# A change to a kernel

A Trainium2 kernel in raw Bass. Each change is traced through the code before it is run; then its result is given, and at the end why.

## The inputs

From the reference program:

~~~python
kernel_name = 'mk_adj_resnorm_d1_adj_r2_415db8'
_drawn_inputs = setup_inputs
def setup_inputs(seed: int=0):
    np.random.seed(seed)
    _w = jnp.asarray
    def _rec_inputs():
        import jax
        import jax.numpy as jnp
        _gk = jax.random.key(seed)
        x = -0.001547 + 1.001 * jax.random.normal(jax.random.fold_in(_gk, 1), (512, 128), jnp.float32)
        _a = jax.random.bernoulli(jax.random.fold_in(_gk, 2), 0.03125, (512, 512))
        adj = _a.astype(jnp.int32)
        return (x, adj)
    x, adj = _rec_inputs()
    def _L0_gnn_setup():
        import jax, jax.numpy as jnp
        import numpy as np
        BT, BN, D, H = (512, 512, 128, 8)
        DH = D // H
        key = jax.random.key(seed)
        ks = jax.random.split(key, 16)
        s = 1.0 / np.sqrt(D)
        return {'h_target': jax.random.normal(ks[0], (BT, D), jnp.float32), 'h_neigh': jax.random.normal(ks[1], (BN, D), jnp.float32), 'adjacency': jax.random.randint(ks[2], (BT, BN), 0, 2, jnp.int32), 'edge_types': jax.random.randint(ks[3], (BT, BN), 0, 2, jnp.int32), 'Wq': jax.random.normal(ks[4], (D, D), jnp.float32) * s, 'bq': jnp.zeros((D,), jnp.float32), 'Wk': jax.random.normal(ks[5], (D, D), jnp.float32) * s, 'bk': jnp.zeros((D,), jnp.float32), 'Wv': jax.random.normal(ks[6], (D, D), jnp.float32) * s, 'bv': jnp.zeros((D,), jnp.float32), 'Wo': jax.random.normal(ks[7], (D, D), jnp.float32) * s, 'bo': jnp.zeros((D,), jnp.float32), 'E': jax.random.normal(ks[8], (2, D), jnp.float32)}
    _L0_gnn_all = _L0_gnn_setup()
    _L0_gnn_in = {k: v for k, v in _L0_gnn_all.items() if k in ('h_neigh', 'Wq', 'bq', 'Wk', 'bk', 'Wv', 'bv', 'Wo', 'bo', 'E')}
    del _L0_gnn_all
    return {'x': x, 'adj': adj, 'L0_gnn_h_neigh': _L0_gnn_in['h_neigh'], 'L0_gnn_Wq': _L0_gnn_in['Wq'], 'L0_gnn_bq': _L0_gnn_in['bq'], 'L0_gnn_Wk': _L0_gnn_in['Wk'], 'L0_gnn_bk': _L0_gnn_in['bk'], 'L0_gnn_Wv': _L0_gnn_in['Wv'], 'L0_gnn_bv': _L0_gnn_in['bv'], 'L0_gnn_Wo': _L0_gnn_in['Wo'], 'L0_gnn_bo': _L0_gnn_in['bo'], 'L0_gnn_E': _L0_gnn_in['E']}
def setup_inputs(seed=0):
    import zlib
    import numpy as np
    out = dict(_drawn_inputs(seed))
    spreads = {'L0_gnn_bq': (0.0, 0.454),
     'L0_gnn_bk': (0.0, 0.8),
     'L0_gnn_bv': (0.0, 0.1),
     'L0_gnn_bo': (0.0, 0.1)}
    factors = {}
    for name, (base, spread) in spreads.items():
        noise = np.random.default_rng([zlib.crc32(name.encode()), seed]).standard_normal(out[name].shape)
        drawn = base * np.exp(spread * noise) if base else spread * noise
        out[name] = jnp.asarray(drawn.astype(out[name].dtype))
    for name, factor in factors.items():
        out[name] = (out[name] * factor).astype(out[name].dtype)
    return out
~~~

## The kernel

This version passes the check below. Lines that stand in the diff are not repeated here, as marked.

~~~python
from contextlib import ExitStack
import numpy as np
import concourse.bass as bass
from concourse import mybir
F32 = mybir.dt.float32
BF16 = mybir.dt.bfloat16
I32 = mybir.dt.int32
ALU = mybir.AluOpType
ACT = mybir.ActivationFunctionType
P = 128
BT = BN = 512
D = 128
H = 8
DH = D // H
NT = BN // P
QUAD = 4
STRIP = P // QUAD
MACROS = 2 * BT // P
SCALE = 1.0 / DH ** 0.5
BIG = float(2.0 ** 100)
# ... lines 21 to 33 stand in the diff
def pool_done(m):
    return sum(len(heads) for heads in POOL_HEADS[:m + 1])
def attention_kernel(nc, kin, qin, vin, x, bv, bo, adj, adj_t, out):
    with ExitStack() as ctx:
        def sb(name, shape, dt=F32):
            return ctx.enter_context(nc.sbuf_tensor(name, shape, dt))
        def psum(name, shape, dt=F32):
# ... lines 41 to 50 stand in the diff
        x_sb = sb("x_sb", [P, BT // P, D])
        bv_sb = sb("bv_sb", [P, D])
        bo_sb = sb("bo_sb", [P, D])
        adj_sb = sb("adj_sb", [P, BT // P, BN], I32)
        adj_t_sb = sb("adj_t_sb", [P, NT, BT], I32)
        mask_max = sb("mask_max", [P, BT // P, BN], BF16)
        mask_t = sb("mask_t", [P, NT, BT], BF16)
        msg = sb("msg", [P, BN])
        k_sb = sb("k_sb", [P, 2, BN])
        q_sb = sb("q_sb", [P, 2, BT])
        qs = sb("qs", [P, MACROS, P])
        minus = sb("minus", [P, 1])
        k_less = sb("k_less", [P, 2])
        k_bias = sb("k_bias", [P, 2])
        v_sb = sb("v_sb", [P, NT, D])
        v_ones = sb("v_ones", [P, NT, H, STRIP])
        ident = sb("ident", [P, P], BF16)
        ident32 = sb("ident32", [P, P])
        zeros = sb("zeros", [P, BN], BF16)
        one = sb("one", [P, 1])
        masked = sb("masked", [P, QUAD, BN], BF16)
        peak = sb("peak", [P, 2, P])
        probs = sb("probs", [P, MACROS, QUAD, NT, P])
        o_sb = sb("o_sb", [P, MACROS, P])
        r_denom = sb("r_denom", [P, MACROS, QUAD])
        o_norm = sb("o_norm", [P, BT // P, H, DH])
        o_back = sb("o_back", [P, BT // P, P])
        xb = sb("xb", [P, BT // P, D])
        res = sb("res", [P, BT // P, D])
        stats = sb("stats", [P, BT // P, 6])
        mean_var = sb("mean_var", [P, BT // P, 2])
        eps = sb("eps", [P, 1])
        guard = sb("guard", [P, 1])
        std = sb("std", [P, BT // P, 1])
        rstd = sb("rstd", [P, BT // P, 1])
        y_sb = sb("y_sb", [P, BT // P, D])
        kin_in = [sem(f"kin_in{i}") for i in range(2)]
        qin_in = [sem(f"qin_in{i}") for i in range(2)]
        vin_in, x_in, bv_in, bo_in = sem("vin_in"), sem("x_in"), sem("bv_in"), sem("bo_in")
        adj_in = [sem(f"adj_in{i}") for i in range(BT // P)]
        adj_t_in = [sem(f"adj_t_in{i}") for i in range(2)]
        zeroed, consts_ready, ones_ready = sem("zeroed"), sem("consts_ready"), sem("ones_ready")
        zeros_ready, tables_loaded, eps_ready = sem("zeros_ready"), sem("tables_loaded"), sem("eps_ready")
        set_up, guard_ready, peak_zeroed = sem("set_up"), sem("guard_ready"), sem("peak_zeroed")
        less_ready, bias_ready = sem("less_ready"), sem("bias_ready")
        e_proj, k_proj, q_proj, v_proj = sem("e_proj"), sem("k_proj"), sem("q_proj"), sem("v_proj")
        k_act, k_dve, q_act = sem("k_act"), sem("k_dve"), sem("q_act")
        msg_ready, v_copied, v_ready, xb_ready = sem("msg_ready"), sem("v_copied"), sem("v_ready"), sem("xb_ready")
        mask0_ready, mask_ready, mask_t_ready = sem("mask0_ready"), sem("mask_ready"), sem("mask_t_ready")
        unit_scored = [sem(f"unit_scored{g}") for g in range(QUAD)]
        unit_maxed = [sem(f"unit_maxed{g}") for g in range(QUAD)]
        peak_turned, shifted = sem("peak_turned"), sem("shifted")
        scored = [sem(f"scored{g}") for g in range(QUAD)]
        exped, pool_masked = sem("exped"), sem("pool_masked")
        summed, o_copied = sem("summed"), sem("o_copied")
        o_turned, inverted, o_ready = sem("o_turned"), sem("inverted"), sem("o_ready")
        back_turned, back_ready = sem("back_turned"), sem("back_ready")
        projected, res_ready = sem("projected"), sem("res_ready")
        stats_ready, aggregated = sem("stats_ready"), sem("aggregated")
        std_ready, rstd_ready = sem("std_ready"), sem("rstd_ready")
        y_ready, y_out = sem("y_ready"), sem("y_out")
        h_t = kin_sb[:, KH:KH + BN]
        e_1 = kin_sb[:, KE + 1:KE + 2]
        x_t = qin_sb[:, QX:QX + BT]
        w_k = [kin_sb[:, KW0:KW0 + P], kin_sb[:, KW1:KW1 + P]]
        w_q = [qin_sb[:, QW + P * q:QW + P * (q + 1)] for q in range(2)]
        def strip(g):
            return slice(STRIP * g, STRIP * (g + 1))
        def head(g):
# ... lines 120 to 132 stand in the diff
            return slice(PARTS[part].start, PARTS[part].stop)
        block = ctx.enter_context(nc.Block())
        @block.sync
        def _(sp):
            sp.dma_start(qin_sb[:, 0:QX + P], qin[:, 0:QX + P]).then_inc(qin_in[0], 16)
            adj_v = adj.rearrange("(i p) n -> p i n", p=P)
            adj_t_v = adj_t.rearrange("(t p) b -> p t b", p=P)
            def load_adj(i):
                sp.dma_start(adj_sb[:, i, :], adj_v[:, i, :]).then_inc(adj_in[i], 16)
            def load_adj_t(half):
                bs = slice(2 * P * half, 2 * P * (half + 1))
                sp.dma_start(adj_t_sb[:, :, bs], adj_t_v[:, :, bs]).then_inc(adj_t_in[half], 16)
            load_adj(0)
            sp.dma_start(vin_sb[:], vin).then_inc(vin_in, 16)
            load_adj_t(0)
            load_adj(1)
            load_adj(2)
            load_adj_t(1)
            load_adj(3)
            sp.dma_start(x_sb[:], x.rearrange("(i p) d -> p i d", p=P)).then_inc(x_in, 16)
            sp.dma_start(bo_sb[:], bo.partition_broadcast(P)).then_inc(bo_in, 16)
            out_v = out.rearrange("(i p) d -> p i d", p=P)
            for n in range(len(PARTS)):
                sp.wait_ge(y_ready, PARTS[n].stop)
                sp.dma_start(out_v[:, tiles_of(n), :], y_sb[:, tiles_of(n), :]).then_inc(y_out, 16)
            sp.wait_ge(y_out, 16 * len(PARTS))
        @block.gpsimd
        def _(pool):
            nc.gpsimd.memset(ident32[:], 0.0).then_inc(zeroed, 1)
            nc.gpsimd.memset(ident[:], 0.0).then_inc(zeroed, 1)
            pool.wait_ge(zeroed, 2)
            for to in (ident32, ident):
                nc.gpsimd.affine_select(out=to[:], in_=to[:], compare_op=ALU.not_equal, fill=1.0,
                                        base=0, pattern=[[-1, P]], channel_multiplier=1).then_inc(consts_ready, 1)
            nc.gpsimd.memset(v_ones[:, :, :, DH:STRIP], 1.0).then_inc(ones_ready, 1)
            pool.wait_ge(bv_in, 16)
            pool.wait_ge(v_copied, 1)
            nc.gpsimd.tensor_tensor(v_ones[:, :, :, 0:DH], v_sb[:].rearrange("p t (h d) -> p t h d", h=H),
                                    bv_sb[:].rearrange("p (o h d) -> p o h d", o=1, h=H)
                                            .broadcast_to([P, NT, H, DH]),
# ... lines 173 to 179 stand in the diff
                for g in POOL_HEADS[m]:
                    mask_probs(m, g)
            pool.wait_ge(x_in, 16)
            pool.wait_ge(bo_in, 16)
            for i in range(BT // P):
                nc.gpsimd.tensor_tensor(xb[:, i, :], x_sb[:, i, :], bo_sb[:], ALU.add).then_inc(xb_ready, 1)
        @block.scalar
        def _(act):
            act.dma_start(kin_sb[:, 0:KW1], kin[:, 0:KW1]).then_inc(kin_in[0], 16)
            act.dma_start(kin_sb[:, KW1:KIN], kin[:, KW1:KIN]).then_inc(kin_in[1], 16)
            act.dma_start(qin_sb[:, QX + P:QIN], qin[:, QX + P:QIN]).then_inc(qin_in[1], 16)
# ... lines 191 to 196 stand in the diff
                return qin_sb[:, QB + q:QB + q + 1]
            def mask_for_max(i):
# ... lines 199 to 208 stand in the diff
                nc.scalar.activation(probs[:, m, g, :, :], score_bank(m, g)[:].rearrange("p (t b) -> p t b", t=NT),
# ... lines 210 to 216 stand in the diff
            nc.scalar.activation(k_sb[:, 0, 0:2 * P], ps_s[0][:, 0:2 * P], ACT.Identity,
                                 bias=k_bias[:, 0:1]).then_inc(k_act, 1)
            act.wait_ge(q_proj, 1)
            nc.scalar.activation(q_sb[:, 0, 0:P], ps_s[2][:, 0:P], ACT.Identity, bias=q_bias(0)).then_inc(q_act, 1)
            act.wait_ge(k_proj, 3)
# ... lines 222 to 273 stand in the diff
            nc.vector.memset(eps[:], EPS).then_inc(eps_ready, 1)
            nc.vector.memset(guard[:], TINY).then_inc(set_up, 1)
            nc.vector.memset(minus[:], 1.0).then_inc(set_up, 1)
            nc.vector.memset(peak[:], 0.0).then_inc(peak_zeroed, 1)
            dve.wait_ge(set_up, 2)
            for g in range(QUAD):
                nc.vector.memset(guard[head(g), :], 0.0).then_inc(guard_ready, 1)
            for g in range(QUAD):
                nc.vector.memset(minus[head(g), :], 0.0).then_inc(set_up, 1)
            dve.wait_ge(kin_in[0], 16)
            dve.wait_ge(set_up, 2 + QUAD)
            nc.vector.tensor_scalar(k_less[:], kin_sb[:, KB:KB + 2], minus[:], None, ALU.subtract).then_inc(less_ready, 1)
            def bias_of_k(q):
                dve.wait_ge(e_proj, q + 1)
                nc.vector.tensor_tensor(k_bias[:, q:q + 1], ps_o[:, q:q + 1], k_less[:, q:q + 1],
                                        ALU.add).then_inc(bias_ready, 1)
            dve.wait_ge(less_ready, 1)
            bias_of_k(0)
            dve.wait_ge(adj_in[0], 16)
            nc.vector.tensor_scalar(mask_max[:, 0, :], adj_sb[:, 0, :], 0.0, -BIG,
                                    ALU.is_equal, ALU.mult).then_inc(mask0_ready, 1)
            dve.wait_ge(bias_ready, 1)
            dve.wait_ge(k_proj, 2)
            nc.vector.tensor_scalar(k_sb[:, 0, 2 * P:4 * P], ps_s[1][:, 0:2 * P], k_bias[:, 0:1], None,
                                    ALU.add).then_inc(k_dve, 1)
            bias_of_k(1)
            def unit_max(m, g):
                if m % 2 == 0 and g == 0:
                    if m == 0:
                        dve.wait_ge(mask0_ready, 1)
                        dve.wait_ge(peak_zeroed, 1)
                    else:
                        dve.wait_ge(mask_ready, m // 2)
                dve.wait_ge(unit_scored[g], m + 1)
# ... lines 308 to 314 stand in the diff
                dve.wait_ge(peak_turned, m + 1)
                nc.vector.tensor_tensor(qs[:, m, :], o_turn, q_sb[:, m % 2, tile(m // 2)], ALU.add).then_inc(shifted, 1)
# ... lines 317 to 335 stand in the diff
                nc.vector.tensor_tensor(out_, turned[:, :, :, 0:DH],
# ... lines 337 to 346 stand in the diff
                nc.vector.tensor_scalar(o_sb[:, m, :], sum_of(m), guard[:], None, ALU.add).then_inc(o_copied, 1)
            def residual(part):
# ... lines 349 to 355 stand in the diff
                for i in PARTS[part]:
                    nc.vector.bn_stats(stats[:, i, :], res[:, i, :]).then_inc(stats_ready, 1)
                for i in PARTS[part]:
                    dve.wait_ge(stats_ready, i + 1)
                    nc.vector.bn_aggr(mean_var[:, i, :], stats[:, i, :]).then_inc(aggregated, 1)
            def finish(part):
                ts = tiles_of(part)
                dve.wait_ge(std_ready, part + 1)
                nc.vector.reciprocal(rstd[:, ts, :], std[:, ts, :]).then_inc(rstd_ready, 1)
                dve.wait_ge(rstd_ready, part + 1)
# ... lines 366 to 386 stand in the diff
            pe.wait_ge(zeros_ready, 1)
            for _ in range(WARM):
                nc.tensor.matmul(ps_u[0][:], zeros[:, 0:P], zeros[:], start=True, stop=True)
            def project_e(q):
                nc.tensor.matmul(ps_o[:, q:q + 1], w_k[q], e_1, start=True, stop=True).then_inc(e_proj, 1)
            def project_k(q, to, cols):
                nc.tensor.matmul(to, w_k[q], h_t[:, cols], start=True, stop=True).then_inc(k_proj, 1)
            def project_q(q, to, cols):
                nc.tensor.matmul(to, w_q[q], x_t[:, cols], start=True, stop=True).then_inc(q_proj, 1)
# ... lines 396 to 426 stand in the diff
                for g in heads:
                    if by_pool(m, g):
                        bank_free(m, g)
                for t in range(NT):
                    for g in heads:
                        last = nc.tensor.matmul(score_bank(m, g)[:, tile(t)], k_sb[strip(g), q, tile(t)],
                                                qs[strip(g), m, :], start=by_pool(m, g), stop=True,
                                                skip_group_check=True)
                        if t == NT - 1:
# ... lines 436 to 451 stand in the diff
                                                probs[:, m, g, t, :], start=(t == 0), stop=(t == NT - 1))
                last.then_inc(summed, 1)
            pe.wait_ge(kin_in[0], 16)
            project_e(0)
            project_k(0, ps_s[0][:, 0:2 * P], slice(0, 2 * P))
            project_k(0, ps_s[1][:, 0:2 * P], slice(2 * P, 4 * P))
            pe.wait_ge(qin_in[0], 16)
            project_q(0, ps_s[2][:, 0:P], slice(0, P))
            pe.wait_ge(kin_in[1], 16)
            pe.wait_ge(bias_ready, 1)
            project_e(1)
# ... lines 463 to 544 stand in the diff
    import concourse.bacc as bacc
    from concourse.bass_utils import run_bass_kernel_spmd
    x, adj = np.asarray(x), np.asarray(adj)
    def strips(a):
        a = a.reshape(*a.shape[:-1], 2, QUAD, DH)
        return np.pad(a, [(0, 0)] * (a.ndim - 1) + [(0, STRIP - DH)]).reshape(*a.shape[:-3], 2, P)
    w_k, w_q = strips(np.asarray(L0_gnn_Wk).T), strips(np.asarray(L0_gnn_Wq).T)
    arrays = {
        "kin": np.concatenate([w_k[:, 0], strips(np.asarray(L0_gnn_bk)).T, np.asarray(L0_gnn_E).T,
                               np.asarray(L0_gnn_h_neigh).T, w_k[:, 1]], axis=1),
        "qin": np.concatenate([w_q[:, 0], w_q[:, 1], strips(np.asarray(L0_gnn_bq)).T, x.T], axis=1),
        "vin": np.concatenate([np.asarray(L0_gnn_Wv).T, np.asarray(L0_gnn_Wo).T], axis=1),
        "x": x,
        "bv": np.asarray(L0_gnn_bv),
        "bo": np.asarray(L0_gnn_bo),
        "adj": adj,
        "adj_t": adj.T,
    }
    arrays = {name: np.ascontiguousarray(a) for name, a in arrays.items()}
    nc = bacc.Bacc("TRN2", target_bir_lowering=False, num_devices=1)
    args = [nc.dram_tensor(name, a.shape, mybir.dt.from_np(a.dtype), kind="ExternalInput").ap()
            for name, a in arrays.items()]
    out = nc.dram_tensor("out", (BT, D), F32, kind="ExternalOutput").ap()
    attention_kernel(nc, *args, out)
    result = run_bass_kernel_spmd(nc, [arrays], core_ids=[0])
    return result.results[0]["out"]
~~~

## The check

Each version is built for the chip and then run in the instruction-level simulator with its race detector on. The run must end, and the outputs must be finite and agree with the reference within bounds. A version can fail by a data race, a semaphore race, a deadlock, NaN or inf, wrong values, a read of memory that it has not written, or a refusal by the build. The simulator fills memory that was never written with NaN and refuses most reads of bytes that still belong to an earlier tile.

## Change 1, to the kernel above

~~~diff
--- before.py
+++ after.py
@@ -21,13 +21,14 @@
 FLOOR = -float(2.0 ** 99)
 TINY = 1e-30
 EPS = 1e-5
-WARM = 8
+WARM = 9
 KW0, KB, KE, KH, KW1 = 0, P, P + 2, P + 4, P + 4 + BN
 KIN = KW1 + P
 QW, QB, QX = 0, 2 * P, 2 * P + 2
 QIN = QX + BT
 LASTM = MACROS - 1
-POOL_HEADS = [[1, 2, 3] if m < LASTM else [] for m in range(MACROS)]
+HEADS = [2, 3, 0, 1]
+POOL_HEADS = [HEADS, [0, 1], [3, 0, 1], [0, 1], [3, 0, 1], [0, 1], [0, 1], [2]]
 PARTS = [range(0, 2), range(2, 3), range(3, 4)]
 def by_pool(m, g):
     return g in POOL_HEADS[m]
@@ -41,10 +42,10 @@
             return ctx.enter_context(nc.psum_tensor(name, shape, dt))
         def sem(name):
             return ctx.enter_context(nc.semaphore(name))
-        ps_u = [psum(f"ps_u{g}", [P, BN]) for g in range(QUAD)]
-        ps_s = [psum(f"ps_s{i}", [P, BN]) for i in range(3)]
+        ps_u = [psum(f"ps_u{i}", [P, BN]) for i in range(3)]
+        ps_s = [psum(f"ps_s{g}", [P, BN]) for g in range(QUAD)]
         ps_o = psum("ps_o", [P, 512])
-        o_sum, o_turn = ps_o[:, 0:P], ps_o[:, P:2 * P]
+        o_turn = ps_o[:, P:2 * P]
         kin_sb = sb("kin_sb", [P, KIN])
         qin_sb = sb("qin_sb", [P, QIN])
         vin_sb = sb("vin_sb", [P, 2 * D])
@@ -120,13 +121,15 @@
             return slice(STRIP * g, STRIP * g + DH)
         def tile(i):
             return slice(P * i, P * (i + 1))
+        def unit_bank(m, g):
+            return ps_u[(QUAD * m + g) % 3]
         def score_bank(m, g):
-            return ps_u[g] if m == LASTM else ps_s[(QUAD * m + g) % 3]
+            return {0: ps_u[0], 1: ps_u[2], 2: ps_s[2], 3: ps_u[1]}[g] if m == LASTM else ps_s[g]
         def sum_of(m):
-            return ps_s[0][:, 0:P] if m == LASTM - 1 else o_sum
-        turn_bank = [ps_s[1], ps_s[1], ps_u[0]]
-        back_bank = [ps_s[2][:, 0:2 * P], ps_s[2][:, 0:P], ps_u[1][:, 0:P]]
-        out_bank = [ps_s[2][:, 2 * P:4 * P], ps_s[2][:, 2 * P:3 * P], ps_u[2][:, 0:P]]
+            return {LASTM - 2: ps_s[3], LASTM - 1: ps_s[0]}.get(m, ps_o)[:, 0:P]
+        turn_place = [ps_s[1][:], ps_s[3][:, 2 * P:4 * P], ps_s[0][:, 2 * P:4 * P]]
+        back_place = [ps_s[1][:, 0:2 * P], ps_s[3][:, 0:P], ps_s[0][:, 0:P]]
+        out_place = [ps_s[1][:, 2 * P:4 * P], ps_s[3][:, P:2 * P], ps_s[0][:, P:2 * P]]
         def macros_of(part):
             return range(2 * PARTS[part].start, 2 * PARTS[part].stop)
         def tiles_of(part):
@@ -173,7 +176,7 @@
                                     ALU.add).then_inc(v_ready, 1)
             def mask_probs(m, g):
                 pool.wait_ge(adj_t_in[m // 4], 16)
-                pool.wait_ge(exped, QUAD * m + g + 1)
+                pool.wait_ge(exped, QUAD * m + HEADS.index(g) + 1)
                 p = probs[:, m, g, :, :].bitcast(I32)
                 nc.gpsimd.tensor_tensor(p, p, adj_t_sb[:, :, tile(m // 2)], ALU.mult).then_inc(pool_masked, 1)
             for m in range(MACROS):
@@ -191,6 +194,7 @@
             act.dma_start(bv_sb[:], bv.partition_broadcast(P)).then_inc(bv_in, 16)
             act.wait_ge(zeros_ready, 1)
             nc.scalar.activation(one[:], zeros[:, 0:1], ACT.Exp).then_inc(tables_loaded, 1)
+            act.wait_ge(tables_loaded, 1)
             act.wait_ge(kin_in[0], 16)
             nc.scalar.activation(msg[:], h_t, ACT.Identity, bias=e_1).then_inc(msg_ready, 1)
             def q_bias(q):
@@ -199,10 +203,9 @@
                 act.wait_ge(adj_in[i], 16)
                 nc.scalar.activation(mask_max[:, i, :], adj_sb[:, i, :], ACT.Copy, bias=-BIG,
                                      scale=BIG).then_inc(mask_ready, 1)
-            def mask_for_scores(half):
-                act.wait_ge(adj_t_in[half], 16)
-                bs = slice(2 * P * half, 2 * P * (half + 1))
-                nc.scalar.activation(mask_t[:, :, bs], adj_t_sb[:, :, bs], ACT.Copy, bias=-BIG,
+            def mask_for_scores(i):
+                act.wait_ge(adj_t_in[i // 2], 16)
+                nc.scalar.activation(mask_t[:, :, tile(i)], adj_t_sb[:, :, tile(i)], ACT.Copy, bias=-BIG,
                                      scale=BIG).then_inc(mask_t_ready, 1)
             def exp(m, g):
                 act.wait_ge(scored[g], m + 1)
@@ -210,7 +213,8 @@
                                      ACT.Exp, scale=SCALE).then_inc(exped, 1)
             def copy_o(m):
                 act.wait_ge(summed, m + 1)
-                act.wait_ge(shifted, min(m + 3, MACROS))
+                if m < LASTM - 3:
+                    act.wait_ge(shifted, m + 3)
                 nc.scalar.activation(o_sb[:, m, :], sum_of(m), ACT.Identity, bias=guard[:]).then_inc(o_copied, 1)
             act.wait_ge(k_proj, 1)
             act.wait_ge(bias_ready, 1)
@@ -222,52 +226,48 @@
             act.wait_ge(bias_ready, 2)
             nc.scalar.activation(k_sb[:, 1, :], ps_s[0][:], ACT.Identity, bias=k_bias[:, 1:2]).then_inc(k_act, 1)
             act.wait_ge(q_proj, 2)
-            nc.scalar.activation(q_sb[:, 1, 0:P], ps_s[2][:, P:2 * P], ACT.Identity,
+            nc.scalar.activation(q_sb[:, 1, 0:P], ps_s[3][:, 0:P], ACT.Identity,
                                  bias=q_bias(1)).then_inc(q_act, 1)
             act.wait_ge(q_proj, 3)
             nc.scalar.activation(q_sb[:, 0, P:BT], ps_s[1][:, 0:BT - P], ACT.Identity,
                                  bias=q_bias(0)).then_inc(q_act, 1)
-            mask_for_max(1)
-            act.wait_ge(v_proj, 1)
-            nc.scalar.activation(v_sb[:], ps_s[1][:].rearrange("p (t d) -> p t d", t=NT), ACT.Copy).then_inc(v_copied, 1)
             act.wait_ge(q_proj, 4)
             nc.scalar.activation(q_sb[:, 1, P:BT], ps_s[2][:, 0:BT - P], ACT.Identity,
                                  bias=q_bias(1)).then_inc(q_act, 1)
+            mask_for_max(1)
+            act.wait_ge(v_proj, 1)
+            nc.scalar.activation(v_sb[:], ps_s[3][:].rearrange("p (t d) -> p t d", t=NT), ACT.Copy).then_inc(v_copied, 1)
             mask_for_scores(0)
-            exp(0, 0)
-            exp(0, 1)
             mask_for_max(2)
             act.wait_ge(guard_ready, QUAD)
             for p in range(2, MACROS):
-                exp(p - 2, 2)
-                exp(p - 2, 3)
-                if p >= 3:
+                for g in HEADS:
+                    exp(p - 2, g)
+                if 3 <= p < LASTM:
                     copy_o(p - 3)
-                exp(p - 1, 0)
-                exp(p - 1, 1)
-                if p == 2:
+                if p == 3:
                     mask_for_max(3)
-                if p == 3:
-                    mask_for_scores(1)
-            exp(LASTM - 1, 2)
-            exp(LASTM - 1, 3)
-            copy_o(LASTM - 2)
-            for g in range(QUAD):
-                exp(LASTM, g)
+                if p in (2, 4, 5):
+                    mask_for_scores(1 if p == 2 else p - 2)
+            for m in (LASTM - 1, LASTM):
+                for g in HEADS:
+                    exp(m, g)
+            act.wait_ge(eps_ready, 1)
+            nc.scalar.activation(one[:], eps[:], ACT.Sqrt).then_inc(tables_loaded, 1)
+            copy_o(LASTM)
             def copy_back(part):
                 act.wait_ge(back_turned, part + 1)
-                nc.scalar.activation(o_back[:, tiles_of(part), :],
-                                     back_bank[part].rearrange("p (i b) -> p i b", b=P), ACT.Copy).then_inc(back_ready, 1)
+                nc.scalar.activation(o_back[:, tiles_of(part), :], back_place[part].rearrange("p (i b) -> p i b", b=P),
+                                     ACT.Copy).then_inc(back_ready, 1)
             def deviation(part):
                 act.wait_ge(eps_ready, 1)
                 act.wait_ge(aggregated, PARTS[part].stop)
                 nc.scalar.activation(std[:, tiles_of(part), :], mean_var[:, tiles_of(part), 1:2], ACT.Sqrt,
                                      bias=eps[:]).then_inc(std_ready, 1)
-            deviation(0)
-            copy_back(1)
-            deviation(1)
-            copy_back(2)
-            deviation(2)
+            for part in range(len(PARTS)):
+                copy_back(part)
+            for part in range(len(PARTS)):
+                deviation(part)
         @block.vector
         def _(dve):
             nc.vector.memset(zeros[:], 0.0).then_inc(zeros_ready, 1)
@@ -308,7 +308,7 @@
                 if m:
                     dve.wait_ge(unit_maxed[g], m)
                 at = STRIP * g + DH
-                nc.vector.tensor_tensor_reduce(masked[:, g, :], ps_u[g][:], mask_max[:, m // 2, :], 1.0, FLOOR,
+                nc.vector.tensor_tensor_reduce(masked[:, g, :], unit_bank(m, g)[:], mask_max[:, m // 2, :], 1.0, FLOOR,
                                                ALU.add, ALU.max, peak[:, m % 2, at:at + 1]).then_inc(unit_maxed[g], 1)
             def shift(m):
                 dve.wait_ge(q_act, 1 + m % 2 if m < 2 else 3 + m % 2)
@@ -317,19 +317,18 @@
             for m in range(MACROS):
                 unit_max(m, 0)
                 unit_max(m, 1)
-                if m >= 2:
+                if m in (1, 2, LASTM):
                     shift(m - 1)
                 unit_max(m, 2)
+                if 2 < m < LASTM:
+                    shift(m - 1)
                 unit_max(m, 3)
-                if m == 0:
-                    pass
-                if m == 1:
-                    shift(0)
+            shift(LASTM)
             def normalise(part):
                 ms = macros_of(part)
                 n = len(ms)
                 dve.wait_ge(o_turned, part + 1)
-                turned = turn_bank[part][:, 0:n * P].rearrange("p (m g j) -> p m g j", m=n, g=QUAD)
+                turned = turn_place[part].rearrange("p (m g j) -> p m g j", m=n, g=QUAD)
                 nc.vector.reciprocal(r_denom[:, ms.start:ms.stop, :], turned[:, :, :, DH]).then_inc(inverted, 1)
                 dve.wait_ge(inverted, part + 1)
                 out_ = o_norm[:, tiles_of(part), :, :].rearrange("p i (q g) d -> p (i q) g d", q=2)
@@ -337,10 +336,6 @@
                                         r_denom[:, ms.start:ms.stop, :].rearrange("p m (g o) -> p m g o", o=1)
                                                                        .broadcast_to(list(out_.shape)),
                                         ALU.mult).then_inc(o_ready, 1)
-            def copy_back(part):
-                dve.wait_ge(back_turned, part + 1)
-                nc.vector.tensor_copy(o_back[:, tiles_of(part), :],
-                                      back_bank[part].rearrange("p (i b) -> p i b", b=P)).then_inc(back_ready, 1)
             def copy_o(m):
                 dve.wait_ge(guard_ready, QUAD)
                 dve.wait_ge(summed, m + 1)
@@ -349,7 +344,7 @@
                 ts = tiles_of(part)
                 dve.wait_ge(projected, part + 1)
                 dve.wait_ge(xb_ready, BT // P)
-                nc.vector.tensor_tensor(res[:, ts, :], out_bank[part].rearrange("p (i d) -> p i d", d=D),
+                nc.vector.tensor_tensor(res[:, ts, :], out_place[part].rearrange("p (i d) -> p i d", d=D),
                                         xb[:, ts, :], ALU.add).then_inc(res_ready, 1)
             def moments(part):
                 dve.wait_ge(res_ready, part + 1)
@@ -366,21 +361,20 @@
                 for i in PARTS[part]:
                     nc.vector.tensor_scalar(y_sb[:, i, :], res[:, i, :], mean_var[:, i, 0:1], rstd[:, i, :],
                                             ALU.subtract, ALU.mult).then_inc(y_ready, 1)
-            shift(LASTM)
+            copy_o(LASTM - 3)
+            copy_o(LASTM - 2)
             normalise(0)
-            copy_back(0)
+            copy_o(LASTM - 1)
+            normalise(1)
+            normalise(2)
             residual(0)
             moments(0)
-            copy_o(LASTM - 1)
-            normalise(1)
-            copy_o(LASTM)
             residual(1)
             moments(1)
-            normalise(2)
+            residual(2)
+            moments(2)
             finish(0)
             finish(1)
-            residual(2)
-            moments(2)
             finish(2)
         @block.tensor
         def _(pe):
@@ -396,31 +390,36 @@
             def units(m, heads):
                 q, i = m % 2, m // 2
                 for g in heads:
-                    if m:
-                        pe.wait_ge(unit_maxed[g], m)
-                    nc.tensor.matmul(ps_u[g][:], q_sb[strip(g), q, tile(i)], k_sb[strip(g), q, :],
+                    if m or g == 3:
+                        m_free, g_free = divmod(QUAD * m + g - 3, QUAD)
+                        pe.wait_ge(unit_maxed[g_free], m_free + 1)
+                    nc.tensor.matmul(unit_bank(m, g)[:], q_sb[strip(g), q, tile(i)], k_sb[strip(g), q, :],
                                      start=True, stop=True).then_inc(unit_scored[g], 1)
             def turn_peaks(m):
                 for g in range(QUAD):
                     pe.wait_ge(unit_maxed[g], m + 1)
                 if m:
                     pe.wait_ge(shifted, m)
+                if m >= LASTM - 1:
+                    pe.wait_ge(o_copied, LASTM - 3)
                 for g in range(QUAD):
                     last = nc.tensor.matmul(o_turn[strip(g), :], peak[:, m % 2, strip(g)], ident32[:],
                                             start=True, stop=True)
                 last.then_inc(peak_turned, 1)
+            def exp_done(m, g):
+                pe.wait_ge(exped, QUAD * m + HEADS.index(g) + 1)
             def bank_free(m, g):
-                sn = QUAD * m + g
-                if m == LASTM:
-                    pe.wait_ge(unit_maxed[g], MACROS)
-                elif sn >= 3:
-                    pe.wait_ge(exped, sn - 2)
+                if m == LASTM and g != 2:
+                    pe.wait_ge(unit_maxed[{0: 2, 1: 1, 3: 3}[g]], MACROS)
+                elif m:
+                    exp_done(m - 1, g)
             def mask_scores(m, heads):
                 for g in heads:
-                    bank_free(m, g)
-                    pe.wait_ge(mask_t_ready, m // 4 + 1)
-                    nc.tensor.matmul(score_bank(m, g)[:], ident[:], mask_t[:, :, tile(m // 2)],
-                                     start=True, stop=False, skip_group_check=True)
+                    if not by_pool(m, g):
+                        bank_free(m, g)
+                        pe.wait_ge(mask_t_ready, m // 2 + 1)
+                        nc.tensor.matmul(score_bank(m, g)[:], ident[:], mask_t[:, :, tile(m // 2)],
+                                         start=True, stop=False, skip_group_check=True)
             def scores(m, heads):
                 q = m % 2
                 pe.wait_ge(shifted, m + 1)
@@ -436,16 +435,18 @@
                             last.then_inc(scored[g], 1)
             def values(m):
                 q = m % 2
-                if m < LASTM - 1:
-                    if m:
-                        pe.wait_ge(o_copied, m)
-                        pe.wait_ge(shifted, m + 2)
+                if m < LASTM - 3:
+                    pe.wait_ge(o_copied, m)
+                    pe.wait_ge(shifted, m + 2)
+                elif m == LASTM - 3:
+                    pe.wait_ge(o_copied, m)
+                    pe.wait_ge(shifted, MACROS)
+                elif m < LASTM:
+                    exp_done(LASTM - 1, {LASTM - 2: 3, LASTM - 1: 0}[m])
                 else:
-                    pe.wait_ge(exped, QUAD * LASTM)
-                    pe.wait_ge(o_copied, LASTM - 1)
+                    pe.wait_ge(o_copied, LASTM - 2)
                 pe.wait_ge(exped, QUAD * (m + 1))
-                if POOL_HEADS[m]:
-                    pe.wait_ge(pool_masked, pool_done(m))
+                pe.wait_ge(pool_masked, pool_done(m))
                 for t in range(NT):
                     for g in range(QUAD):
                         last = nc.tensor.matmul(sum_of(m)[strip(g), :], v_ones[:, t, QUAD * q + g, :],
@@ -463,82 +464,78 @@
             pe.wait_ge(q_act, 1)
             pe.wait_ge(k_act, 1)
             pe.wait_ge(k_dve, 1)
-            units(0, range(QUAD))
+            units(0, [0, 1, 2])
             project_k(1, ps_s[0][:], slice(0, BN))
-            project_q(1, ps_s[2][:, P:2 * P], slice(0, P))
+            units(0, [3])
+            project_q(1, ps_s[3][:, 0:P], slice(0, P))
             pe.wait_ge(qin_in[1], 16)
             project_q(0, ps_s[1][:, 0:BT - P], slice(P, BT))
             pe.wait_ge(k_act, 2)
             pe.wait_ge(q_act, 2)
-            units(1, range(QUAD))
+            units(1, [0, 1])
             pe.wait_ge(consts_ready, 2)
             pe.wait_ge(bias_ready, 2)
             turn_peaks(0)
+            units(1, [2])
+            project_q(1, ps_s[2][:, 0:BT - P], slice(P, BT))
+            units(1, [3])
             pe.wait_ge(vin_in, 16)
             pe.wait_ge(msg_ready, 1)
-            pe.wait_ge(q_act, 3)
             for t in range(NT):
-                last = nc.tensor.matmul(ps_s[1][:, tile(t)], msg[:, tile(t)], vin_sb[:, 0:D], start=True, stop=True)
+                last = nc.tensor.matmul(ps_s[3][:, tile(t)], msg[:, tile(t)], vin_sb[:, 0:D], start=True, stop=True)
             last.then_inc(v_proj, 1)
-            project_q(1, ps_s[2][:, 0:BT - P], slice(P, BT))
-            mask_scores(0, [0])
-            pe.wait_ge(v_copied, 1)
-            scores(0, [0, 1])
             pe.wait_ge(q_act, 4)
             for p in range(2, MACROS):
                 units(p, [0, 1])
+                if p == 2:
+                    pe.wait_ge(v_copied, 1)
                 scores(p - 2, [2, 3])
-                if p >= 3:
-                    if p == 3:
-                        pe.wait_ge(v_ready, 1)
-                        pe.wait_ge(ones_ready, 1)
+                scores(p - 2, [0, 1])
+                units(p, [2, 3])
+                if p == 3:
+                    pe.wait_ge(v_ready, 1)
+                    pe.wait_ge(ones_ready, 1)
+                if 3 <= p < LASTM:
                     values(p - 3)
                 turn_peaks(p - 1)
-                mask_scores(p - 1, [0])
-                units(p, [2, 3])
-                scores(p - 1, [0, 1])
-            scores(LASTM - 1, [2, 3])
+                mask_scores(p - 1, HEADS)
+            scores(LASTM - 1, HEADS)
+            mask_scores(LASTM, [1, 0])
+            turn_peaks(LASTM)
+            mask_scores(LASTM, [3, 2])
+            scores(LASTM, HEADS)
+            values(LASTM - 3)
             values(LASTM - 2)
             def turn_o(part):
                 ms = macros_of(part)
                 pe.wait_ge(o_copied, ms.stop)
                 if part == 0:
-                    pe.wait_ge(exped, QUAD * LASTM - 2)
-                if part == 1:
-                    pe.wait_ge(o_ready, 1)
+                    exp_done(LASTM - 1, 1)
                 for m in ms:
-                    last = nc.tensor.transpose(turn_bank[part][:, tile(m - ms.start)], o_sb[:, m, :], ident32[:])
+                    last = nc.tensor.transpose(turn_place[part][:, tile(m - ms.start)], o_sb[:, m, :], ident32[:])
                 last.then_inc(o_turned, 1)
             def turn_back(part):
                 pe.wait_ge(o_ready, part + 1)
-                if part == 0:
-                    pe.wait_ge(exped, QUAD * LASTM - 1)
-                if part == 1:
-                    pe.wait_ge(res_ready, 1)
                 for i in PARTS[part]:
-                    last = nc.tensor.transpose(back_bank[part][:, tile(i - PARTS[part].start)],
+                    last = nc.tensor.transpose(back_place[part][:, tile(i - PARTS[part].start)],
                                                o_norm[:, i, :, :].rearrange("p h d -> p (h d)"), ident32[:])
                 last.then_inc(back_turned, 1)
             def project(part):
                 pe.wait_ge(back_ready, part + 1)
                 for i in PARTS[part]:
-                    last = nc.tensor.matmul(out_bank[part][:, tile(i - PARTS[part].start)], o_back[:, i, :],
+                    last = nc.tensor.matmul(out_place[part][:, tile(i - PARTS[part].start)], o_back[:, i, :],
                                             vin_sb[:, D:2 * D], start=True, stop=True)
                 last.then_inc(projected, 1)
-            turn_peaks(LASTM)
             turn_o(0)
-            mask_scores(LASTM, range(QUAD))
-            scores(LASTM, range(QUAD))
+            values(LASTM - 1)
+            turn_o(1)
+            values(LASTM)
             turn_back(0)
-            values(LASTM - 1)
+            turn_back(1)
+            turn_o(2)
             project(0)
-            turn_o(1)
-            turn_back(1)
-            values(LASTM)
+            turn_back(2)
             project(1)
-            pe.wait_ge(exped, QUAD * MACROS)
-            turn_o(2)
-            turn_back(2)
             project(2)
 def kernel(x, adj, L0_gnn_h_neigh, L0_gnn_Wq, L0_gnn_bq, L0_gnn_Wk, L0_gnn_bk, L0_gnn_Wv, L0_gnn_bv,
            L0_gnn_Wo, L0_gnn_bo, L0_gnn_E):
~~~

### Trace

1. The hunks, in order:
- Constants: WARM 9, `HEADS = [2, 3, 0, 1]`, new `POOL_HEADS`.
- PSUM: `ps_u` has 3 banks, `ps_s` 4, `ps_o` 1.
- Helpers: new `unit_bank`, `score_bank`, `sum_of` and `*_place`.
- Pool: the `exped` count follows HEADS.
- ACT: `tables_loaded` wait; `mask_for_scores` per tile; `copy_o` guard; new order, an early Sqrt, `copy_o(LASTM)` and all `copy_back`.
- DVE: unit banks, shift positions; `copy_o` of macros 4, 5, 6; new tail.
- PE: unit waits, `exp_done`, `bank_free`, `values`, prologue, loop and tail.

2. Space. PSUM is 3 + 4 + 1 = 8 banks of 2 KiB, and there are 8. SBUF tensors are unchanged. Each matmul writes at most 512 fp32, one bank.

3. Unit ring. Unit n = 4m+g uses `ps_u[n % 3]` and waits for unit n-3. (0,3): n=3, bank 0, waits `unit_maxed[0]` 1. (1,0): n=4, bank 1, waits `unit_maxed[1]` 1. (3,0): n=12, bank 0, waits (2,1). (7,3): n=31, bank 1, waits (7,0), count 8. `divmod` gives exactly these. The last users are bank 0: (7,2), bank 1: (7,3), bank 2: (7,1). The map in `bank_free`, `{0: 2, 1: 1, 3: 3}`, with score banks 0→`ps_u[0]`, 1→`ps_u[2]`, 3→`ps_u[1]`, matches.

4. Prologue banks. `project_k(1, ps_s[0])` follows `k_act` 1. `ps_s[1]` is rewritten after `k_dve` 1. `ps_s[3]` takes q, is read at `q_act` 2, which PE awaits before v. `ps_s[2]` is rewritten after `q_act` 1. Before the first scores PE awaits `q_act` 4 and `v_copied`, so all four score banks are free; `k_act` 2 was awaited too.

5. Does the DVE order deadlock with PE? m=1: `shift(0)` follows (1,1), and `turn_peaks(0)` stands before `units(1, [2])`. m=2: PE's `units(2, [2, 3])` needs (2,0), which DVE does before `shift(1)`; then `turn_peaks(1)` runs. m=5: (5,3) needs (5,0), before `shift(4)`. m=7: `shift(6)` follows (7,1), while PE needs only (7,0) before `turn_peaks(6)`. No cycle. `peak[:, m % 2]` is overwritten after `shift(m-2)` has awaited its turn.

6. Masks and exps. `mask_t_ready` must reach m//2+1. Tile 0 is made before the loop, tile 1 at p=2, tile 2 at p=4, tile 3 at p=5; PE needs them at the end of p=2, 3, 5 and 7. Max masks 1, 2, 3 are made before the loop, before it, and at p=3; DVE needs them at m=2, 4, 6. Both hold. ACT runs exps in HEADS order, so `QUAD * m + HEADS.index(g) + 1` is the exact count for `exp_done` and Pool. Pool's lists, such as `[3, 0, 1]`, follow that order. `pool_done(m)` counts 4, 6, 9, up to the last `[2]`.

7. Can `ps_o` collide? It holds sums in columns 0:P and turned peaks in P:2P, and the Trainium skill's PSUM page says different engines collide within a bank and quadrant even on disjoint columns. For m=0: values at p=3 wait `shifted` 2; `turn_peaks(2)` follows; ACT's copy waits `shifted` 3. `values(1)` waits `o_copied` 1. m=3: the copy waits `shifted` 6, and `turn_peaks(6)` waits `o_copied` 4. `turn_peaks(7)` writes after `shifted` 7, and `values(4)` waits `shifted` 8. DVE copies macro 4, count 5; `values(7)` waits `o_copied` 5. Closed.

8. Tail banks.
- `values(5)` in `ps_s[3]` waits for exp (6,3), and `values(6)` in `ps_s[0]` for exp (6,0).
- `turn_o(0)` in `ps_s[1]` waits for exp (6,1) and `o_copied` 4.
- `turn_o(1)` in `ps_s[3]` waits `o_copied` 6, after DVE's read of sum 5.
- `turn_o(2)` in `ps_s[0]` waits `o_copied` 8.
- Each `turn_back` waits `o_ready`, which follows DVE's reads; each `project` waits `back_ready`, which follows ACT's read of the same bank.

The writes of a tail part use columns that no live reader still needs. Macro 7's exps read `ps_u` and `ps_s[2]`, which nothing rewrites.

9. Tail order. DVE runs copies 4 and 5, `normalise(0)`, copy 6, `normalise(1)`, `normalise(2)`. PE runs `turn_o(0)`, `values(6)`, `turn_o(1)`, `values(7)`, `turn_back(0)`, `turn_back(1)`, `turn_o(2)`, `project(0)`. `turn_back(1)` needs only `normalise(1)`. ACT's `copy_o(7)` precedes `copy_back(0)`, which needs only `turn_back(0)`. The residuals wait for projections, and the deviations for `aggregated`. It runs to the end. The second write of `one` follows ACT's own `tables_loaded` 1 wait.

10. Who increments `o_copied`, and in what order? ACT does macros 0 to 3, DVE does 4, 5, 6, and ACT does 7. From ACT to DVE: `values(4)` waits `o_copied` 4, and copy 4 waits `summed` 5, so the first four precede it. From DVE to ACT: copy 7 waits only `act.wait_ge(summed, m + 1)`, 8. The PE chain before that increment holds `turn_o(1)`'s wait `o_copied` 6 and `values(7)`'s `pe.wait_ge(o_copied, LASTM - 2)`, 5. Nothing awaits 7. DVE's copy 6 waits `summed` 7 and stands behind `normalise(0)`. So DVE's seventh copy and ACT's eighth are unordered.

11. What does that do? If DVE is late, `values(7)` completes, ACT copies macro 7 and raises `o_copied` from 6 to 7, then DVE raises it to 8; otherwise the reverse. The waits for 5 and 6 precede both on PE, so neither can be met early. The only wait left, `pe.wait_ge(o_copied, ms.stop)` with 8, needs every increment, so the values stay right.

12. Is it still a fault of the check? The wait for 8 can be met by DVE's increment or by ACT's, which is the wording of a semaphore race. In the old text `values` of macros 6 and 7 waited `o_copied` 6, which ordered ACT's copies before DVE's; after that DVE alone incremented. That ordering between engines is lost. Against it, `y_out` gets three DMA increments and one wait for their total, though from a single issuing queue. The Trainium skill does not say how a detector treats a sum from two engines.

13. Weighing. Banks, buffers, counts and progress all close, and values should agree. The one loose place is `o_copied`, raised by DVE (macro 6) and ACT (macro 7) with no order between them before the wait for 8. It is harmless to the data, but a detector that wants one identifiable increment behind each wait would report it. The forecast is a semaphore race there, with a pass nearly as likely.

Verdict before the run: it fails with a semaphore race (chance of passing: 46 in 100).

### Result

The version passed the check. It also gave the right result on a Trainium2 chip.

## Why change 1 passed

A near version failed with a data race:

~~~text
RaceCondition: Single-core race (core 0)
READ(probs) without proper synchronization with prior op WRITE(probs) which is Activation instruction #24, but this READ is only synchronized with Activation instructions through #22.
Prior Instruction I-196 : ACT Activation wait:S[scored0]>=2 out=[dt.float32@probs_set+2048:[[16384, 128], [1, 512]]] in=[dt.float32@ps_s0_set:[[512, 128], [1, 512]], 0, 0.25, 0] func=ActivationFunctionType.Exp  update:S[exped]++1
[cut]
~~~

From that version to this one:

~~~diff
--- before.py
+++ after.py
@@ -177,5 +177,5 @@
             def mask_probs(m, g):
                 pool.wait_ge(adj_t_in[m // 4], 16)
-                pool.wait_ge(exped, QUAD * m + g + 1)
+                pool.wait_ge(exped, QUAD * m + HEADS.index(g) + 1)
                 p = probs[:, m, g, :, :].bitcast(I32)
                 nc.gpsimd.tensor_tensor(p, p, adj_t_sb[:, :, tile(m // 2)], ALU.mult).then_inc(pool_masked, 1)
~~~

One place that the change could break was Pool's wait before it masks `probs`. ACT now issues each macro's exps in `HEADS = [2, 3, 0, 1]`, so head 0's exp is the third, not the first. The line `pool.wait_ge(exped, QUAD * m + HEADS.index(g) + 1)` counts in that order.

The near version had `pool.wait_ge(exped, QUAD * m + g + 1)`. Its message names a write at `probs_set+2048` waiting on `scored0>=2`. One macro of `probs` is 4·4·128 = 2048 fp32 per partition, so the write is `exp(1, 0)`. Pool's list for macro 1 is `[0, 1]`. The old line waits for 5, the new one for 7: the same gap of two as #24 against #22. The message does not show the reader; `mask_probs(1, 0)` is likely, since `values` waits for all of a macro's exps. Macro 0 escaped because Pool first takes head 2, waiting for 3, then head 3, waiting for 4, which is every exp of that macro.

The rule, from the code and the message, is that the awaited count must include the write being read.

The suspected `o_copied` overlap is harmless: PE's waits for 5 and 6 precede ACT's increment, DVE raises its own increments in order, and 8 needs all increments. The simulator run passed and, separately, the chip run gave the right result.

The trace in hindsight. Step 12 went wrong, and step 13 built the forecast on it. It read "The wait for 8 can be met by DVE's increment or by ACT's" as a semaphore race. It assumed, without a rule behind it, that two engines raising one semaphore before a wait for their total is a fault.

Steps 10 and 11 already held the answer. Nothing waits for 7. `pe.wait_ge(o_copied, LASTM - 2)` wants 5 and `turn_o(1)` wants 6, and both stand on PE ahead of the matmuls of `values(7)` that ACT's copy of macro 7 needs. The last wait, `pe.wait_ge(o_copied, ms.stop)` with 8, needs both increments in either order. No early release is possible, and the run reported none. Step 11 was too strong in saying that the waits for 5 and 6 precede both increments: DVE's copy 6 waits `summed` 7, which `values(6)` raises ahead of `turn_o(1)`, so its increment may land before those waits. That is harmless, because DVE's copies 4 and 5 have raised theirs first.

Step 6 did reach the place the near version broke, with the right counts, but did not rank it as the riskiest line. The passing version has the unordered increments; they are no fault there.

To carry over. When a change reorders the producers behind one counting semaphore, recompute every consumer's threshold from the new issue order. For increments left unordered between two engines, ask whether any wait could be met by only some of those it needs; a wait for the full total, as here, cannot.
